# Windowed attention with 64 full queries per head, layer norms and feed-forward projection

A Trainium2 kernel in raw Bass, and a series of changes to it. Each change is traced through the code, then its result is given.

The kernel normalises the input rows and projects them to queries, keys and values. For every pair of heads it runs windowed attention, plus full attention for the 62 queries of largest norm and for the first and last token. Four batches of eight head pairs run, the first three of them in a hardware loop, and a final phase adds the residual, normalises again and applies a linear layer. Weight slices of the stream alternate between two buffers: the sync queue loads `w_raw[b]`, GpSimd splits it into `w_hi[b]` and `w_lo[b]`, and TensorE multiplies from them in three terms. ScalarE and VectorE evacuate PSUM. Cumulative counts on hand-placed semaphores such as `raw_in`, `w_split`, `proj_done`, `ctx_set` and `h_set` order the engines.

## The inputs

The reference program's inputs, by name, type and shape:

~~~text
L0_attn_hidden_states: float32 [4, 1024, 1024]
L0_attn_Wq: float32 [1024, 1024]
L0_attn_bq: float32 [1024]
L0_attn_Wk: float32 [1024, 1024]
L0_attn_bk: float32 [1024]
L0_attn_Wv: float32 [1024, 1024]
L0_attn_bv: float32 [1024]
L0_ffn_weight: float32 [1024, 1024]
L0_ffn_scale_weight: float32 [1024]
L0_ffn_bias: float32 [1024]
~~~

## The kernel

This version passes the check below. Parts that the changes do not touch are left out, as marked.

~~~python
from contextlib import ExitStack
import concourse.bass as bass
from concourse import mybir
F32 = mybir.dt.float32
F32R = mybir.dt.float32r
U32 = mybir.dt.uint32
ALU = mybir.AluOpType
ACT = mybir.ActivationFunctionType
AX = mybir.AxisListType
P = 128
BATCH, SEQ, HID, HEADS = 4, 1024, 1024, 16
HD = HID // HEADS
PAIRS = HEADS // 2
KC = HID // P
TILES = SEQ // P
HALF = 512
BLK = 128
STEPS = SEQ // (2 * BLK)
TOPK = 64
EPS = 1e-5
SLICES = 3 * PAIRS
BUFS = SLICES // 2
EVENTS = STEPS + 1
MISC = 4
ROUNDS = BATCH + 1
NEWTON = 3
ROOT_GUESS = 0x5F3759DF
GUESS_LINKS = 5
LN_LINKS = GUESS_LINKS + 3 * NEWTON
SKIP = float(1 << 20)
ROWS = BATCH * SEQ * HEADS
TOKENS = BATCH * SEQ
OUT_TILES = TOKENS // P
AHEAD = 2
REST = OUT_TILES - AHEAD
TOP_STEPS = 3 * (TOPK // 8)
TOP_LINKS = TOP_STEPS + 5
HALF_HEADS = HEADS // 2
HALF_PAIRS = PAIRS // 2
def build(nc, rows_in, cols_in, wstream, bq, bk, bv, scale_ffn, bias_ffn, out):
    q_rows = nc.dram_tensor("q_rows", (SEQ * HEADS, HD), F32, kind="Internal").ap()
    ctx_rows = nc.dram_tensor("ctx_rows", (ROWS, HD), F32, kind="Internal").ap()
    stat_rows = nc.dram_tensor("stat_rows", (BATCH, 2, SEQ), F32, kind="Internal").ap()
    idx_dram = nc.dram_tensor("idx_dram", (BATCH, 2 * HEADS * TOPK), U32, kind="Internal").ap()
# ... lines 45 to 47 left out
    with ExitStack() as ctx:
        FIRST = TILES // 2
        def sb(name, shape, dt=F32):
            return ctx.enter_context(nc.sbuf_tensor(name, shape, dt))
        def sem(name):
            return ctx.enter_context(nc.semaphore(name))
# ... lines 54 to 62 left out
        kT_hi, kT_lo = sb("kT_hi", [P, SEQ], F32R), sb("kT_lo", [P, SEQ], F32R)
        vT = sb("vT", [P, SEQ])
        v_nat = sb("v_nat", [P, TILES + 1, 2, P], F32R)
        probs = sb("probs", [P, SEQ])
        pT_hi, pT_lo = sb("pT_hi", [P, SEQ + P], F32R), sb("pT_lo", [P, SEQ + P], F32R)
        x_buf, x_norm = sb("x_buf", [P, 2, HID]), sb("x_norm", [P, 2, HID])
        ident = sb("ident", [P, P])
        bq_c, bk_c, bv_c = sb("bq_c", [P, PAIRS]), sb("bk_c", [P, PAIRS]), sb("bv_c", [P, PAIRS])
        bias_b = sb("bias_b", [P, HID])
        ln_stats, ln_mv = sb("ln_stats", [P, TILES, 2, 6]), sb("ln_mv", [P, TILES, 2])
        ln_var, ln_bits = sb("ln_var", [P, TILES]), sb("ln_bits", [P, TILES], U32)
        ln_rstd, ln_sq, ln_less = (sb(name, [P, TILES]) for name in ("ln_rstd", "ln_sq", "ln_less"))
        ln_minus_half = sb("ln_minus_half", [P, TILES])
        first_sum, first_neg, first_sq = (sb(name, [P, TILES - FIRST]) for name in ("first_sum", "first_neg", "first_sq"))
        zero_c = sb("zero_c", [P, 1])
        norms = sb("norms", [P, TILES, HEADS])
# ... lines 79 to 104 left out
        proj = ctx.enter_context(nc.psum_tensor("proj", [P, 2, 512], F32))
        score = ctx.enter_context(nc.psum_tensor("score", [P, 1024], F32))
        turn = ctx.enter_context(nc.psum_tensor("turn", [P, 1024], F32))
        pv = ctx.enter_context(nc.psum_tensor("pv", [P, 512], F32))
        misc = ctx.enter_context(nc.psum_tensor("misc", [P, 512], F32))
# ... lines 110 to 145 left out
        g_set = sem("g_set"); scattered = sem("scattered")
        h_set = sem("h_set"); hb_set = sem("hb_set"); lin_done = [sem(f"lin_done{h}") for h in range(2)]
        o_set = sem("o_set")
        ahead_in = [sem(f"ahead_in{b}") for b in range(AHEAD)]
        ahead_h_set = sem("ahead_h_set"); ahead_hb_set = sem("ahead_hb_set"); ahead_norm_set = sem("ahead_norm_set")
        ahead_turned = sem("ahead_turned"); ahead_hi_set = sem("ahead_hi_set"); ahead_split = sem("ahead_split")
        ahead_done = [sem(f"ahead_done{b}") for b in range(AHEAD)]
        ahead_out = [sem(f"ahead_out{b}") for b in range(AHEAD)]
        ahead_stored = sem("ahead_stored")
        o_stored = [sem(f"o_stored{b}") for b in range(2)]
        def window(i):
            lo, hi = max(0, i * BLK - BLK // 2), min(SEQ, (i + 1) * BLK + BLK // 2)
            return lo, hi, lo - (i * BLK - BLK // 2)
        def groups(s):
            if s == 0:
                return [(0, 64, 256), (1, 0, 256)]
            if s == STEPS - 1:
                return [(0, 0, 256), (1, 0, 192)]
            return [(None, 0, 256)]
        def tile_tokens(j):
            return max(0, P * j - 64), min(SEQ, P * j + 64)
        V_GROUPS = [[(0, 0), (8, 128), (1, 256), (2, 384)], [(3, 0), (4, 128), (5, 256), (6, 384)], [(7, 0)]]
        V_PIECES = [[(64, 0, TILES, 2, 0), (P, 1, 1, 2, 256)], [(P, 3, 1, 4, 0)], [(P, 7, 1, 1, 0)]]
        AHEAD_AT = {(5, 0): ("add", 0), (5, 1): ("add", 1), (5, 2): ("moments", 0), (5, 3): ("moments", 1), (5, 4): ("roots", 0),
                    (6, 0): ("roots", 1), (6, 2): ("normalise", 0), (6, 3): ("normalise", 1)}
        COLS = list(range(KC - 3)) + [KC - 1, KC - 3, KC - 2]
        SCALE_AT = {(4, 1): (0,), (4, 2): (1,), (4, 3): (2,), (4, 6): (3,), (5, 1): (4,), (5, 2): (5,), (5, 3): (6,), (6, 1): (7,)}
        LO_AT = {(6, 4): (0, 1, 2), (6, 5): (3, 4), (6, 6): (5, 6, 7), (7, 1): (0, 1, 2, 3), (7, 2): (4, 5, 6, 7)}
        HI_AT = {(6, 4): (0, 1, 2, 3), (6, 5): (4, 5, 6, 7), (7, 0): (0, 1, 2, 3), (7, 1): (4, 5, 6, 7)}
        def column(k):
            return x_buf[:, 1, :] if k == KC - 1 else q_store[:, k, :]
        X_COUNT = 2 * TILES
        score_banks = [score[:, h * 512:h * 512 + 512] for h in range(2)]
        proj_banks, turn_banks = [proj[:, h, :] for h in range(2)], [turn[:, h * 512:h * 512 + 512] for h in range(2)]
        passed = sem("passed")
        def apart(eng):
            eng.sem_inc(passed, 1)
        block = ctx.enter_context(nc.Block())
        @block.sync
        def _(sp):
            for b in range(2):
                sp.sem_inc(q_stored[b], 16)
                sp.sem_inc(o_stored[b], 16)
            sp.sem_inc(col_in, 16)
            for t in range(TILES):
                if t >= 4:
                    sp.wait_ge(first_in[t % 4], 16)
                sp.dma_start(q_store[:, t, :], rows_in[t]).then_inc(first_in[t % 4], 16)
                if t == 1:
                    for dst, src in ((bq_c, bq), (bk_c, bk), (bv_c, bv)):
                        sp.dma_start(dst[:, :], src).then_inc(const_in, 16)
            def load_slice(n, i):
                b, count = i % 2, n * BUFS + i // 2
                sp.wait_ge(w_split[b], count + 1)
                sp.dma_start(w_raw[b][:, :], wstream[i % SLICES]).then_inc(raw_in[b], 16)
            def store_ctx(n, hp, s):
                sp.wait_ge(ctx_set, n * (PAIRS * STEPS) + hp * STEPS + s + 1 + STEPS)
                sp.dma_start(ctx_tiles[:, bass.ds(n * TILES + 2 * s, 2), bass.ds(hp * P, P)],
                             ctx_out[:, s % 2].rearrange("p b h d -> p b (h d)")).then_inc(ctx_stored[s % 2], 16)
# ... lines 205 to 217 left out
            def load_last_column(n, following):
                if following:
                    sp.wait_ge(rows_seen, n * TILES + TILES)
                    apart(sp)
                sp.dma_start(x_buf[:, 1, :], cols_in[n * KC + 2 * KC - 1]).then_inc(last_col_in, 16)
            def save_stats(n):
                sp.wait_ge(stat_set, n + 1)
                apart(sp)
                for i, src in enumerate((ln_mv[:, :, 0], ln_rstd[:, :])):
                    sp.dma_start(stat_rows[n, i].rearrange("(t p) -> p t", p=P), src,
                                 allow_slow_non_contiguous=True).then_inc(stat_out, 16)
            def spread_stats(n):
                sp.wait_ge(stat_out, n * 32 + 32)
# ... lines 231 to 235 left out
            def spread_scale(n):
                sp.wait_ge(top_step, (n + 1) * (2 * TOP_LINKS))
                sp.dma_start(rstd_b, scale_ffn.partition_broadcast(P)).then_inc(stat_in, 16)
# ... lines 239 to 245 left out
            def load_x(t, b):
                sp.dma_start(x_buf[:, b, :], rows_in[t + AHEAD]).then_inc(lin_in[b], 16)
                sp.dma_start(lin_c[:, b, :], ctx_tiles[:, t + AHEAD, :]).then_inc(lin_in[b], 16)
# ... lines 249 to 255 left out
            def stores(n, hp, next_slices, following):
                if next_slices:
                    sp.wait_ge(w_split[0], n * BUFS + PAIRS // 2 + 3 + hp)
                    sp.dma_start(w_raw[0][:, :], next_slices[0]).then_inc(raw_in[0], 16)
                if hp == HALF_PAIRS:
                    if following:
                        spread_stats(n)
# ... lines 263 to 272 left out
                store_ctx(n, hp, 2)
                if hp == HALF_PAIRS - 1 and following:
                    save_stats(n)
                store_ctx(n, hp, 3)
            def batch(n, following):
                sp.wait_ge(xT_set, n * X_COUNT + X_COUNT)
                apart(sp)
                if following:
                    load_rows(n, 0)
                for i in range(PAIRS):
                    for h in range(2):
                        if h == 0:
                            load_slice(n, i + 4)
                        sp.wait_ge(q_nat_set[h], n * PAIRS + i + 1)
                        sp.dma_start(q_tiles[:, 4 * h:4 * h + 4, i * P:i * P + P],
                                     q_nat[:, 4 * h:4 * h + 4, :]).then_inc(q_stored[h], 16)
                if following:
                    load_rows(n, 1)
                apart(sp)
                for hp in range(PAIRS):
                    if hp < KC - 1:
                        load_column(n, hp)
                    if hp < PAIRS - 2:
                        stores(n, hp, [wstream[PAIRS + 4 + 2 * hp], wstream[PAIRS + 5 + 2 * hp]], following)
                    else:
                        i = 2 * (hp - PAIRS + 2)
                        stores(n, hp, [wstream[i], wstream[i + 1]] if following else None, following)
                    if hp < 2 and following:
                        load_rows(n, hp + 2)
                    if hp == 2:
                        load_last_column(n, following)
            for i in range(2):
                load_slice(0, i)
            sp.dma_start(bias_b[:, :], bias_ffn.partition_broadcast(P)).then_inc(bias_in, 16)
            for i in range(2, 4):
                load_slice(0, i)
            with sp.Fori(0, BATCH - 1) as n:
                batch(n, True)
            batch(BATCH - 1, False)
            def load_pair(j):
                for b in range(2):
                    sp.wait_ge(h_set, 2 * j + b + 1)
                    apart(sp)
                    load_x(2 * j + 2 + b, b)
            EARLY = (BATCH - 1) * TILES - AHEAD
            for b in range(AHEAD):
                sp.wait_ge(ahead_out[b], 2)
                sp.dma_start(out_tiles[b], ahead_c[b]).then_inc(ahead_stored, 16)
            with sp.Fori(0, EARLY // 2 - 1) as j:
                load_pair(j)
            sp.wait_ge(scattered, 16 * BATCH * PAIRS)
            with sp.Fori(EARLY // 2 - 1, REST // 2 - 1) as j:
                load_pair(j)
            for b in range(2):
                sp.wait_ge(o_stored[b], 16 + 16 * REST // 2)
            sp.wait_ge(ahead_stored, 16 * AHEAD)
        @block.gpsimd
        def _(pool):
            for b in range(2):
                pool.sem_inc(w_split[b], 1)
                pool.sem_inc(ctx_stored[b], 16)
            pool.sem_inc(ctx_set, STEPS)
            pool.memset(ident[:, :], 0.0).then_inc(ident_zero, 1)
            pool.wait_ge(ident_zero, 1)
            pool.affine_select(out=ident[:, :], in_=ident[:, :], compare_op=ALU.not_equal, fill=1.0, base=0,
                               pattern=[[-1, P]], channel_multiplier=1).then_inc(ident_set, 1)
            pool.iota(row_base[:, :], [[HALF_HEADS, 2]], base=0, channel_multiplier=1,
                      allow_small_or_imprecise_dtypes=True).then_inc(base_set, 1)
            pool.memset(q_pad[:, :], 0.0).then_inc(pad_zero, 1)
            def split(n, i, b, count, bank=None, done=None):
                pool.wait_ge(raw_in[b], 16 * count + 16)
                if bank is not None:
                    pool.wait_ge(proj_done[bank], done)
                apart(pool)
                pool.tensor_copy(w_hi[b][:, :], w_raw[b][:, :]).then_inc(w_hi_set, 1)
                pool.wait_ge(w_hi_set, n * SLICES + i + 1)
                pool.tensor_tensor(w_lo[b][:, :], w_raw[b][:, :], w_hi[b][:, :].bitcast(F32),
                                   ALU.subtract).then_inc(w_split[b], 1)
            def split_by_half(n, i):
                split(n, i, i % 2, n * BUFS + i // 2, 1, n * SLICES + i - 1)
            def split_even(n, i):
                split(n, i, 0, n * BUFS + i // 2, 0, n * SLICES + i)
            def split_value(n, hp):
                i = PAIRS + 4 + 2 * hp
                split(n, i, 0, n * BUFS + PAIRS // 2 + 2 + hp, 0, n * SLICES + i)
            def split_key(n, hp):
                i = PAIRS + 3 + 2 * hp
                split(n, i, 1, n * BUFS + PAIRS // 2 + 1 + hp, 1, n * SLICES + i - 1)
            def normalise(n, hp, s):
                u = n * PAIRS + hp
                pool.wait_ge(inv_set, u * EVENTS + s + 1)
                pool.wait_ge(pv_free, u * EVENTS + s + 2)
                pool.wait_ge(ctx_stored[s % 2], u * (16 * STEPS // 2) + 16 * (s // 2) + 16)
                pool.tensor_tensor(ctx_out[:, s % 2].rearrange("p b h d -> p h b d"),
                                   pv_sum[:, s % 2].rearrange("p (h b) d -> p h b d", h=2),
                                   row_inv[:, 4 * s:4 * s + 4].rearrange("p (h b) -> p h b", h=2).unsqueeze(3)
                                   .broadcast_to([P, 2, 2, HD]),
                                   ALU.mult).then_inc(ctx_set, 1)
            def store_rows(n, half):
                pool.wait_ge(idx_set, n * 4 + 2 * half + 2)
                apart(pool)
                rows = idx_dram[n].rearrange("(g h s) -> h g s", g=2, s=TOPK)
                pool.dma_start(rows[half * HALF_HEADS:(half + 1) * HALF_HEADS], idx_out[:, :, :]).then_inc(idx_dma, 16)
            def load_columns(n, half):
                pool.wait_ge(idx_dma, n * 32 + 16 * half + 16)
                apart(pool)
                rows = idx_dram[n].rearrange("(g e r s) -> r s g e", g=2, r=2, s=TOPK)
                pairs = slice(half * HALF_PAIRS, (half + 1) * HALF_PAIRS)
                for g in range(2):
                    for r in range(2):
                        pool.dma_start(idx_cols[r * TOPK:r * TOPK + TOPK, g, pairs], rows[r, :, g, pairs],
                                       allow_slow_non_contiguous=True).then_inc(idx_cols_in, 16)
            def gather(n, half):
                pool.wait_ge(idx_cols_in, n * 128 + 64 * half + 64)
                if half == 0:
                    for h in range(2):
                        pool.wait_ge(q_stored[h], n * (16 * PAIRS) + 16 * PAIRS + 16)
                apart(pool)
                for hp in range(half * HALF_PAIRS, (half + 1) * HALF_PAIRS):
                    pool.indirect_dma_start(q_sel[:, hp, :], None, q_rows,
                                            bass.IndirectOffsetOnAxis(ap=idx_cols[:, 0, hp:hp + 1], axis=0)
                                            ).then_inc(sel_in[half], 16)
            def unit(n, hp, key=True, value=True, second_half=False):
                if second_half:
                    store_rows(n, 1)
                if key:
                    split_key(n, hp)
                if second_half:
                    load_columns(n, 1)
                    gather(n, 1)
                for s in range(STEPS - 1):
                    normalise(n, hp, s)
                if value:
                    split_value(n, hp)
                normalise(n, hp, STEPS - 1)
            def add_bias_ahead(n, b):
                pool.wait_ge(ahead_h_set, b + 1)
                pool.wait_ge(w_split[b], (n + 1) * BUFS + 1)
                pool.tensor_tensor(ahead_hb[b], ahead_h[b], bias_b[:, :], ALU.add).then_inc(ahead_hb_set, 1)
            def batch(n, following):
                for i in range(4, PAIRS + 2):
                    split_by_half(n, i)
                store_rows(n, 0)
                split_even(n, PAIRS + 2)
                load_columns(n, 0)
                gather(n, 0)
                apart(pool)
                with pool.Fori(0, HALF_PAIRS) as hp:
                    unit(n, hp)
                unit(n, HALF_PAIRS, second_half=True)
                unit(n, PAIRS - 3)
                unit(n, PAIRS - 2, value=following)
                if not following:
                    pool.wait_ge(bias_in, 16)
                    for b in range(AHEAD):
                        add_bias_ahead(n, b)
                unit(n, PAIRS - 1, key=following, value=following)
                if following:
                    split_by_half(n, SLICES + 3)
                for b in range(2):
                    pool.wait_ge(ctx_stored[b], (n + 1) * (16 * PAIRS * STEPS // 2) + 16)
                pool.wait_ge(g_set, n * PAIRS + PAIRS)
                apart(pool)
                for hp in range(PAIRS):
                    pool.indirect_dma_start(ctx_rows, bass.IndirectOffsetOnAxis(ap=idx_cols[:, 1, hp:hp + 1], axis=0),
                                            g_ctx[:, hp, :], None, bounds_check=ROWS - 1, oob_is_err=False
                                            ).then_inc(scattered, 16)
                pool.wait_ge(scattered, (n + 1) * (16 * PAIRS))
            for b in range(2):
                split(0, b, b, 0)
            split_even(0, 2)
            split_by_half(0, 3)
            with pool.Fori(0, BATCH - 1) as n:
                batch(n, True)
            batch(BATCH - 1, False)
            def add_bias(t, b):
                pool.wait_ge(h_set, t + 1)
                pool.tensor_tensor(lin_hb[:, b, :], lin_h[:, b, :], bias_b[:, :], ALU.add).then_inc(hb_set, 1)
            add_bias(0, 0)
            add_bias(1, 1)
            with pool.Fori(1, REST // 2) as j:
                for b in range(2):
                    pool.wait_ge(o_set, 4 * j + 2 * b)
                    add_bias(2 * j + b, b)
        @block.tensor
        def _(pe):
            pe.wait_ge(ident_set, 1)
            pe.wait_ge(edge_zero, 1)
            def project(b, half, bank, part):
                terms = [(w, x, k) for w, x in ((w_hi, xT_hi), (w_lo, xT_hi), (w_hi, xT_lo)) for k in range(KC)]
                for m in range(12 * part, 12 * part + 12):
                    w, x, k = terms[m]
                    mm = pe.matmul(proj[:, bank, :], w[b][:, k * P:k * P + P], x[:, k, half * HALF:half * HALF + HALF],
                                   start=(m == 0), stop=(m == 23), skip_group_check=True)
                return mm
            def project_half(n, i, half, parts=(0, 1)):
# ... lines 469 to 584 left out
            def turn_gq(u):
                pe.wait_ge(m_set, u * MISC + 3)
                pe.wait_ge(pad_set, u + 1)
                pe.transpose(misc[:, 0:P], q_pad[:, :], ident[:, :]).then_inc(m_turned, 1)
# ... lines 589 to 631 left out
            def turn_ahead(b):
# ... lines 633 to 635 left out
                else:
                    pe.wait_ge(ahead_split, b)
                for k in range(KC):
                    mm = pe.transpose(turn[:, k * P:k * P + P], ahead_c[b][:, k * P:k * P + P], ident[:, :])
                mm.then_inc(ahead_turned, 1)
            def linear_ahead(b, half, part):
                if part == 0:
                    if half == 0:
                        pe.wait_ge(ahead_split, b + 1)
                        pe.wait_ge(proj_free[b], BATCH * SLICES + 1)
                    else:
                        pe.wait_ge(ahead_out[b], half)
                mm = project(b, half, b, part)
                if part == 1:
                    mm.then_inc(ahead_done[b], 1)
            def attend(n, hp, following=True, last=False):
                u = n * PAIRS + hp
                first = n * SLICES + PAIRS + 2 * hp
# ... lines 654 to 669 left out
                if ahead:
                    part(1)
                    pe.wait_ge(ahead_split, AHEAD)
                turn_p(u, 0)
                scores(u, 1, first)
# ... lines 675 to 699 left out
            def opening_q(b, half, part):
                if part == 0 and b == 0:
                    pe.wait_ge(xT_set, (half + 1) * (X_COUNT // 2))
                project_pair(0, 0, b, half, part)
            def head(n):
                turn_early_q(n, 0, 0)
                turn_early_q(n, 0, 1)
                project_half(n, 2, 0)
# ... lines 708 to 758 left out
        def _(act):
# ... lines 760 to 763 left out
            turn8 = turn[:, :].rearrange("p (k t) -> p k t", k=KC)
            def first_hi(t):
                bank = (score_banks, turn_banks)[t % 2]
                for h in range(2):
                    act.wait_ge(x_turned, 2 * t + h + 1)
                    act.copy(xT_hi[:, 4 * h:4 * h + 4, t * P:t * P + P],
                             bank[h].rearrange("p (k t) -> p k t", t=P)).then_inc(xT_hi_set, 1)
# ... lines 771 to 777 left out
            def early_q_out(n, hp, h):
                act.wait_ge(proj_done[hp], n * SLICES + h + 1)
                apart(act)
                act.activation(q_store[:, hp, h * HALF:h * HALF + HALF], proj[:, hp, :], ACT.Identity,
                               bias=bq_c[:, hp:hp + 1]).then_inc(proj_free[hp], 1)
# ... lines 783 to 796 left out
            def norms_out(n, half):
                act.wait_ge(norm_turned, n * 2 + half + 1)
                act.wait_ge(top_step, n * (2 * TOP_LINKS) + half * TOP_LINKS)
                apart(act)
                act.copy(norm_rows[:, 0, :], score[0:HALF_HEADS, :]).then_inc(norm_rows_set, 1)
# ... lines 802 to 828 left out
            def gq_hi_out(u):
                act.wait_ge(m_turned, u * MISC + MISC)
                act.copy(gq_hi[:, :], misc[:, 0:P]).then_inc(m_hi_set, 1)
# ... lines 832 to 845 left out
            def p_hi_out(u, s):
                for h in range(2):
                    act.wait_ge(p_turned, 2 * (u * EVENTS + s) + h + 1)
                    act.copy(pT_hi[:, h * 512:h * 512 + 512], turn[:, h * 512:h * 512 + 512]).then_inc(pT_hi_set, 1)
            def gp_hi_out(u):
                act.wait_ge(p_turned, 2 * (u * EVENTS + EVENTS))
                act.copy(pT_hi[:, 0:1024], turn[:, :])
                act.copy(pT_hi[:, 1024:1152], misc[:, 0:P]).then_inc(pT_hi_set, 2)
            pv4 = pv[:, :].rearrange("p (g d) -> p g d", g=4)
            def pv_lo_out(u, s):
                act.wait_ge(pv_done, u * EVENTS + s + 1)
                act.copy(pv_lo[:, :, :], pv4[:, :, HD:P]).then_inc(pv_lo_set, 1)
            def g_lo_out(u):
                act.wait_ge(pv_done, u * EVENTS + EVENTS)
                act.copy(pv_lo[0:64, 0, :], pv4[0:64, 0, HD:P])
                act.copy(pv_lo[64:P, 0, :], pv4[64:P, 1, HD:P]).then_inc(pv_lo_set, 1)
            def lin_hi(t, b):
                act.wait_ge(lin_turned, t + 1)
                act.copy(xlT_hi[b][:, :].rearrange("p (k t) -> p k t", k=KC), turn8).then_inc(lin_hi_set, 1)
            def ahead_hi(b):
                act.wait_ge(ahead_turned, b + 1)
                act.wait_ge(proj_done[b], BATCH * SLICES)
                act.copy(w_hi[b][:, :].rearrange("p (k t) -> p k t", k=KC), turn8).then_inc(ahead_hi_set, 1)
            def attend(n, hp, following=True, early=False, last=False):
                u = n * PAIRS + hp
                def out(b, h):
# ... lines 872 to 878 left out
                def columns(place):
                    if early or last:
                        for i in HI_AT.get((hp, place), ()):
                            column_hi(n, i, int(last))
# ... lines 883 to 921 left out
            def batch(n, following):
                for hp in range(2):
                    for h in range(2):
                        q_nat_out(n, hp, h)
                q_pairs_out(n, 1)
                q_pairs_out(n, 2, norms_too=True)
                q_pairs_out(n, 3)
                v_out(n, 0, 0)
                k_hi_out(n, 0, 0)
                norms_out(n, 1)
                v_out(n, 0, 1)
                k_hi_out(n, 0, 1)
                with act.Fori(0, PAIRS - 2) as hp:
                    attend(n, hp)
                attend(n, PAIRS - 2, early=True)
                attend(n, PAIRS - 1, following, last=True)
            spare = [vT[:, :], qT_cur[:, :]]
            def first_sums(t):
                k = t - FIRST
                act.wait_ge(first_in[t % 4], 32)
                if k > 1:
                    act.wait_ge(sums_set, k - 1)
                act.activation(spare[k % 2], q_store[:, t, :], ACT.Identity,
                               accum_out=first_sum[:, t - FIRST:t - FIRST + 1]).then_inc(sums_set, 1)
            def first_squares(t):
                k = t - FIRST
                if k > 1:
                    act.wait_ge(squares_set, k - 1)
                act.activation(spare[k % 2], q_store[:, t, :], ACT.Square, bias=first_neg[:, t - FIRST:t - FIRST + 1],
                               accum_out=first_sq[:, t - FIRST:t - FIRST + 1]).then_inc(squares_set, 1)
            for t in range(FIRST, TILES):
                first_sums(t)
            act.wait_ge(sums_set, TILES - FIRST)
            act.mul(first_neg[:, :], first_sum[:, :], -1.0 / HID).then_inc(neg_set, 1)
            act.wait_ge(neg_set, 1)
            first_squares(FIRST)
            first_hi(0)
            first_squares(FIRST + 1)
            first_hi(1)
            first_hi(2)
            first_squares(FIRST + 2)
            first_hi(3)
            first_squares(FIRST + 3)
            for t in range(FIRST, TILES):
                first_hi(t)
            act.wait_ge(const_in, 48)
            for h in range(2):
                for hp in range(2):
                    early_q_out(0, hp, h)
            with act.Fori(0, BATCH - 1) as n:
                batch(n, True)
            batch(BATCH - 1, False)
            def store_out(t, b):
                act.wait_ge(o_set, 2 * t + 4)
                apart(act)
                act.dma_start(out_tiles[t + AHEAD], lin_o[:, b, :]).then_inc(o_stored[b], 16)
            lin_hi(1, 1)
            with act.Fori(0, REST // 2 - 1) as j:
                for b in range(2):
                    store_out(2 * j + b, b)
                    lin_hi(2 * j + b + 2, b)
            for b in range(2):
                store_out(REST - 2 + b, b)
        @block.vector
        def _(dve):
            dve.sem_inc(pv_free, 1)
            dve.sem_inc(o_set, 2)
# ... lines 989 to 995 left out
            dve.wait_ge(edge_zero, 1)
            dve.tensor_scalar(q_sq[:, 0:1], zero_c[:, :], EPS, -0.5, ALU.add, ALU.mult)
            dve.tensor_scalar(q_sq[:, 1:2].bitcast(U32), zero_c[:, :].bitcast(U32), 1, None, ALU.logical_shift_right)
            dve.tensor_tensor(q_sq[:, 2:3], zero_c[:, :], zero_c[:, :], ALU.mult)
# ... lines 1000 to 1002 left out
            def link_of(steps, links, between=None):
# ... lines 1004 to 1009 left out
                return link
            def moments(src, i, last=True, seen=None):
                for half in range(2):
                    stats = dve.bn_stats(ln_stats[:, i, half, :], src[:, half * 512:half * 512 + 512])
# ... lines 1014 to 1017 left out
            def roots(steps, size=1, at=0, between=None, stages=(0, 1), given=None):
# ... lines 1019 to 1022 left out
                if 0 in stages:
# ... lines 1024 to 1030 left out
                    link(last)
                    dve.tensor_scalar(minus_half, ln_mv[:, at:at + size, 1], EPS, -0.5, ALU.add, ALU.mult)
                    link(dve.tensor_scalar(var, ln_mv[:, at:at + size, 1], EPS, None, ALU.add))
                    link(dve.tensor_scalar(bits, var.bitcast(U32), 1, None, ALU.logical_shift_right))
# ... lines 1035 to 1042 left out
            def normalise(src, dst, i, done):
                dve.tensor_scalar(dst, src, ln_mv[:, i, 0:1], ln_rstd[:, i:i + 1], ALU.subtract, ALU.mult).then_inc(done, 1)
            FIRST_STEPS = 2 * LN_LINKS
            ROW_STEPS = (BATCH - 1) * LN_LINKS
# ... lines 1047 to 1086 left out
            def norm_of(n, hp, h):
# ... lines 1088 to 1091 left out
                dve.tensor_reduce(norms[:, 4 * h:4 * h + 4, bass.ds(2 * hp, 2)],
                                  q_sq[:, :].rearrange("p (t h d) -> p t h d", h=2, d=HD),
                                  AX.X, ALU.add).then_inc(norm_set, 1)
                dve.wait_ge(norm_set, n * (2 * PAIRS) + 2 * hp + h + 1)
            def split_q(u, hp):
# ... lines 1097 to 1101 left out
            def k_lo_out(n, hp, h):
                tok = slice(h * HALF, h * HALF + HALF)
                dve.wait_ge(k_hi_set[h], n * PAIRS + hp + 1)
                dve.scalar_tensor_tensor(kT_lo[:, tok], proj[:, 1, :], bk_c[:, bass.ds(hp, 1)],
                                         kT_hi[:, tok].bitcast(F32), ALU.add, ALU.subtract).then_inc(proj_free[1], 1)
            def top_link(n, half, k, ins):
                ins.then_inc(top_step, 1)
                dve.wait_ge(top_step, n * (2 * TOP_LINKS) + half * TOP_LINKS + k)
# ... lines 1110 to 1151 left out
            def gq_lo_out(u):
                dve.wait_ge(m_hi_set, u * MISC + MISC)
                dve.tensor_tensor(gq_lo[:, :], misc[:, 0:P], gq_hi[:, :].bitcast(F32), ALU.subtract).then_inc(m_set, 1)
# ... lines 1155 to 1166 left out
            def global_maxima(u):
                dve.wait_ge(scored, u * EVENTS + EVENTS)
                dve.tensor_reduce(neg_max[:, 4 * STEPS:4 * STEPS + 1], score[:, :], AX.X, ALU.max,
                                  negate=True).then_inc(max_set, 2)
            def p_lo_out(u, s):
                for h in range(2):
# ... lines 1173 to 1188 left out
            def pv_sums(u, s):
                dve.wait_ge(pv_lo_set, u * EVENTS + s + 1)
                dve.wait_ge(ctx_set, u * STEPS + s + STEPS - 1)
                dve.tensor_tensor(pv_sum[:, s % 2], pv4[:, :, 0:HD], pv_lo[:, :, :], ALU.add).then_inc(pv_free, 1)
            def pad_q(n, u, hp, half):
                dve.wait_ge(sel_in[half], (n + 1) * (16 * HALF_PAIRS))
                for h in range(2):
                    r = slice(h * HD, h * HD + HD)
# ... lines 1197 to 1199 left out
            def g_out(n, u, hp):
                dve.wait_ge(pv_lo_set, u * EVENTS + EVENTS)
                dve.tensor_tensor(g_sum[0:64, :], pv4[0:64, 0, 0:HD], pv_lo[0:64, 0, :], ALU.add)
                dve.tensor_tensor(g_sum[64:P, :], pv4[64:P, 1, 0:HD], pv_lo[64:P, 0, :], ALU.add).then_inc(pv_free, 1)
                dve.wait_ge(pv_free, u * EVENTS + EVENTS + 1)
                dve.tensor_scalar(g_ctx[:, bass.ds(hp, 1), :].rearrange("p a d -> p (a d)"), g_sum[:, :],
                                  row_inv[:, 4 * STEPS:4 * STEPS + 1], None, ALU.mult).then_inc(g_set, 1)
            def ahead_norm(what, k):
                steps = FIRST_STEPS + ROW_STEPS
                if what == "add":
                    dve.wait_ge(ahead_in[k], 32)
                    dve.tensor_tensor(ahead_h[k], ahead_h[k], ahead_c[k], ALU.add).then_inc(ahead_h_set, 1)
                elif what == "moments":
                    dve.wait_ge(ahead_h_set, k + 1)
# ... lines 1214 to 1218 left out
            def ahead_lo(b):
                dve.wait_ge(ahead_hi_set, b + 1)
                lo, hi = (x[b][:, :].rearrange("p (k t) -> p k t", k=KC) for x in (w_lo, w_hi))
                dve.tensor_tensor(lo, turn8, hi.bitcast(F32), ALU.subtract).then_inc(ahead_split, 1)
            def out_ahead(b, half):
                cols = slice(half * HALF, half * HALF + HALF)
                dve.wait_ge(ahead_done[b], half + 1)
                dve.wait_ge(ahead_turned, b + 1)
                dve.wait_ge(ahead_hb_set, b + 1)
                dve.tensor_tensor(ahead_c[b][:, cols], proj[:, b, :], ahead_hb[b][:, cols], ALU.add).then_inc(ahead_out[b], 1)
            def lin_moments(t, b, turn2):
                dve.wait_ge(lin_in[b], 32 * turn2 + 32)
                if not (isinstance(t, int) and t < 2):
                    dve.wait_ge(hb_set, t - 1)
                    dve.wait_ge(lin_turned, t - 1)
                dve.tensor_tensor(lin_h[:, b, :], x_buf[:, b, :], lin_c[:, b, :], ALU.add).then_inc(h_set, 1)
                dve.wait_ge(h_set, t + 1)
                moments(lin_h[:, b, :], 0)
            def lin_roots(t):
                roots(FIRST_STEPS + ROW_STEPS + LN_LINKS + t * LN_LINKS)
            def lin_normalise(t, b):
                if isinstance(t, int) and t == 0:
                    dve.wait_ge(ahead_hb_set, AHEAD)
                normalise(lin_h[:, b, :], x_norm[:, b, :], 0, ln_set)
            def lin_norm(t, b, turn2):
                lin_moments(t, b, turn2)
                lin_roots(t)
                lin_normalise(t, b)
            def lin_lo(t, b):
                dve.wait_ge(lin_hi_set, t + 1)
                lo, hi = (x[b][:, :].rearrange("p (k t) -> p k t", k=KC) for x in (xlT_lo, xlT_hi))
                dve.tensor_tensor(lo, turn8, hi.bitcast(F32), ALU.subtract).then_inc(lin_set, 1)
            def attend(n, hp, half, top=(), following=True):
# ... lines 1252 to 1293 left out
                top_norms(3)
                if following and hp == HALF_PAIRS - 1:
                    row_roots(n, 0)
                columns(3)
                if ahead:
                    lin_moments(0, 0, 0)
                pv_sums(u, 2)
                gq_lo_out(u)
# ... lines 1302 to 1305 left out
                top_norms(4)
                if following and hp == HALF_PAIRS - 1:
                    row_roots(n, 1)
                columns(4)
                if ahead:
                    lin_roots(0)
                global_maxima(u)
                if not last:
                    k_lo_out(n, hp + 1, 0)
                pv_sums(u, 3)
                if not last:
                    split_q(u + 1, hp + 1)
                columns(5)
                if ahead:
                    lin_normalise(0, 0)
                    out_ahead(0, 1)
                gp_lo_out(u)
                inverses(u, STEPS)
                top_norms(5)
                if following and hp < HALF_PAIRS - 1:
                    row_moments(n, hp + 1)
                columns(6)
                if not last:
                    k_lo_out(n, hp + 1, 1)
                if ahead:
                    lin_lo(0, 0)
                    out_ahead(1, 1)
                g_out(n, u, hp)
            def first_moments(t):
                dve.wait_ge(first_in[t % 4], 16 * (t // 4) + 16)
                moments(q_store[:, t, :], t, last=(t == FIRST - 1))
            def first_normalise(t):
                normalise(q_store[:, t, :], q_store[:, t, :], t, xn_set)
            def given_means():
                dve.wait_ge(neg_set, 1)
                dve.tensor_scalar(ln_mv[:, FIRST:TILES, 0], first_neg[:, :], -1.0, None, ALU.mult).then_inc(ln_step, 1)
            def given_variances():
                dve.wait_ge(squares_set, TILES - FIRST)
                return dve.tensor_scalar(ln_mv[:, FIRST:TILES, 1], first_sq[:, :], 1.0 / HID, None, ALU.mult)
            for t in range(FIRST):
                first_moments(t)
            roots(0, FIRST)
            for t in range(FIRST):
                first_normalise(t)
            first_lo(0)
            first_lo(1)
            given_means()
            first_lo(2)
            first_lo(3)
            roots(LN_LINKS, FIRST, at=FIRST, given=given_variances)
            first_normalise(FIRST)
            for t in range(FIRST + 1, TILES):
                first_normalise(t)
                first_lo(t - 1)
            first_lo(TILES - 1)
            dve.wait_ge(const_in, 48)
            def batch(n, following):
                with dve.Fori(0, PAIRS // 4) as j:
                    for b, h in ((0, 0), (0, 1), (1, 0), (1, 1)):
                        norm_of(n, 2 * j + b, h)
                if following:
                    row_moments(n, 0)
                for j in range(PAIRS // 4, PAIRS // 2):
                    for i, (b, h) in enumerate(((0, 0), (0, 1), (1, 0), (1, 1))):
                        norm_of(n, 2 * j + b, h)
                        r = 4 * (j - PAIRS // 4) + i
                        for step in range(3 * r, 3 * r + 3):
                            top_find(n, 0, step)
                top_rows(n, 0)
                k_lo_out(n, 0, 0)
                split_q(n * PAIRS, 0)
                top_find(n, 1, 0)
                top_find(n, 1, 1)
                top_find(n, 1, 2)
                k_lo_out(n, 0, 1)
                attend(n, 0, 0, range(3, 9), following)
                attend(n, 1, 0, range(9, 15), following)
                attend(n, 2, 0, range(15, 21), following)
                attend(n, 3, 0, range(21, TOP_STEPS), following)
                for hp in range(HALF_PAIRS, PAIRS):
                    attend(n, hp, 1, (), following)
            with dve.Fori(0, BATCH - 1) as n:
                batch(n, True)
            batch(BATCH - 1, False)
            def lin_out(t, b, half, turn2):
                cols = slice(half * 512, half * 512 + 512)
                dve.wait_ge(lin_done[half], t + 1)
                if half == 0:
                    dve.wait_ge(hb_set, t + 1)
                    dve.wait_ge(o_stored[b], 16 * turn2 + 16)
                dve.tensor_tensor(lin_o[:, b, cols], proj[:, half, :], lin_hb[:, b, cols], ALU.add).then_inc(o_set, 1)
            lin_norm(1, 1, 0)
            with dve.Fori(0, REST // 2 - 1) as j:
                for b in range(2):
                    lin_out(2 * j + b, b, 0, j)
# ... lines 1401 to 1409 left out
def kernel(**inputs):
# ... lines 1411 to 1414 left out
    def slices(w):
        return np.asarray(w).reshape(KC, P, PAIRS, P).transpose(2, 1, 0, 3).reshape(PAIRS, P, KC * P)
    def columns(v):
        return np.ascontiguousarray(np.asarray(v).reshape(-1, P).T)
# ... lines 1419 to 1430 left out
    for name, a in arrays.items():
        given[f"in_{name}"] = a = np.ascontiguousarray(a)
        args.append(nc.dram_tensor(f"in_{name}", a.shape, mybir.dt.from_np(a.dtype), kind="ExternalInput").ap())
    out = nc.dram_tensor("out", (BATCH, SEQ, HID), F32, kind="ExternalOutput").ap()
# ... lines 1435 to 1437 left out
~~~

## The check

Each version is built for the chip and then run in the instruction-level simulator with its race detector on. The run must end, and the outputs must be finite and agree with the reference within bounds. A version can fail by a data race (a PSUM bank conflict among them), a semaphore race, a deadlock, NaN or inf, wrong values, a read of memory that it has not written, or a refusal by the build. The simulator fills memory that was never written with NaN and refuses most reads of bytes that still belong to an earlier tile.

## Change 1, to the kernel above

~~~diff
--- before.py
+++ after.py
@@ -170,8 +170,8 @@
                     (6, 0): ("roots", 1), (6, 2): ("normalise", 0), (6, 3): ("normalise", 1)}
         COLS = list(range(KC - 3)) + [KC - 1, KC - 3, KC - 2]
         SCALE_AT = {(4, 1): (0,), (4, 2): (1,), (4, 3): (2,), (4, 6): (3,), (5, 1): (4,), (5, 2): (5,), (5, 3): (6,), (6, 1): (7,)}
-        LO_AT = {(6, 4): (0, 1, 2), (6, 5): (3, 4), (6, 6): (5, 6, 7), (7, 1): (0, 1, 2, 3), (7, 2): (4, 5, 6, 7)}
-        HI_AT = {(6, 4): (0, 1, 2, 3), (6, 5): (4, 5, 6, 7), (7, 0): (0, 1, 2, 3), (7, 1): (4, 5, 6, 7)}
+        LO_AT = {(6, 3): (0, 1), (6, 4): (2, 3, 4), (6, 5): (5,), (6, 6): (6, 7), (7, 1): (0, 1, 2, 3), (7, 2): (4, 5, 6, 7)}
+        HI_AT = {(6, 3): (0, 1), (6, 4): (2, 3, 4, 5), (6, 5): (6, 7), (7, 0): (0, 1, 2, 3), (7, 1): (4, 5, 6, 7)}
         def column(k):
             return x_buf[:, 1, :] if k == KC - 1 else q_store[:, k, :]
         X_COUNT = 2 * TILES
@@ -408,6 +408,7 @@
             def add_bias_ahead(n, b):
                 pool.wait_ge(ahead_h_set, b + 1)
                 pool.wait_ge(w_split[b], (n + 1) * BUFS + 1)
+                pool.wait_ge(ahead_split, 1)
                 pool.tensor_tensor(ahead_hb[b], ahead_h[b], bias_b[:, :], ALU.add).then_inc(ahead_hb_set, 1)
             def batch(n, following):
                 for i in range(4, PAIRS + 2):
@@ -415,12 +416,21 @@
                 store_rows(n, 0)
                 split_even(n, PAIRS + 2)
                 load_columns(n, 0)
+                split_key(n, 0)
                 gather(n, 0)
                 apart(pool)
-                with pool.Fori(0, HALF_PAIRS) as hp:
+                with pool.Fori(0, HALF_PAIRS - 1) as hp:
                     unit(n, hp)
-                unit(n, HALF_PAIRS, second_half=True)
+                    split_key(n, hp + 1)
+                unit(n, HALF_PAIRS - 1)
+                store_rows(n, 1)
+                split_key(n, HALF_PAIRS)
+                load_columns(n, 1)
+                gather(n, 1)
+                unit(n, HALF_PAIRS)
+                split_key(n, PAIRS - 3)
                 unit(n, PAIRS - 3)
+                split_key(n, PAIRS - 2)
                 unit(n, PAIRS - 2, value=following)
                 if not following:
                     pool.wait_ge(bias_in, 16)
@@ -956,12 +966,12 @@
             act.wait_ge(neg_set, 1)
             first_squares(FIRST)
             first_hi(0)
+            first_hi(1)
             first_squares(FIRST + 1)
-            first_hi(1)
             first_hi(2)
             first_squares(FIRST + 2)
+            first_squares(FIRST + 3)
             first_hi(3)
-            first_squares(FIRST + 3)
             for t in range(FIRST, TILES):
                 first_hi(t)
             act.wait_ge(const_in, 48)
@@ -1329,7 +1339,10 @@
                     k_lo_out(n, hp + 1, 1)
                 if ahead:
                     lin_lo(0, 0)
+                    lin_moments(1, 1, 0)
+                    lin_roots(1)
                     out_ahead(1, 1)
+                    lin_normalise(1, 1)
                 g_out(n, u, hp)
             def first_moments(t):
                 dve.wait_ge(first_in[t % 4], 16 * (t // 4) + 16)
~~~

The change retimes the ahead column tables and the opening ScalarE order, adds an `ahead_split` wait to `add_bias_ahead`, places `split_key` calls outside `unit`, and puts tile 1's `lin_moments`, `lin_roots` and `lin_normalise` into `attend`. Two things are to be checked: whether each key slice is split exactly once per `w_split[1]` count, and whether tile 1 advances `h_set` and `ln_set` exactly once.

`split_key(n, hp)` calls `split` on buffer 1 with i = 11 + 2·hp. At n = 0 the new `split_key(n, 0)` waits for `raw_in[1]` at 96 and `proj_done[1]` at 10, copies into `w_hi[1]`, waits for `w_hi_set` at 12, and issues the subtract that reads `w_hi[1]` and takes `w_split[1]` from 6 to 7. `unit` keeps `key=True`, so `unit(n, 0)` repeats the call with the same counts, all already met. In between, `gather` waits only on `idx_cols_in` and `q_stored`, which DMAs raise. The Trainium skill's GPSIMD page says completion does not hold back the next Pool instruction. The second `tensor_copy` therefore writes `w_hi[1]` with no semaphore wait ordering it after the subtract's read: a data race. A chip suffers too, because `w_split[1]` reaches 8 for one slice.

In `attend`, tile 1 raises `h_set` and `ln_set` once, and `lin_norm(1, 1, 0)` after the batches raises both again. `h_set` becomes 3, so the repeat's wait for 2 orders nothing. This second fault comes after all batches; the race on `w_hi[1]` arises in the first.

Verdict: it fails with a data race.

Result: the version failed with a data race.

~~~text
RaceCondition: Single-core race (core 0)
WRITE(w_hi1) without proper synchronization with prior op READ(w_hi1) which is Pool instruction #38, but this WRITE is only synchronized with Pool instructions through #37.
Prior Instruction I-1056 :  PL TensorTensor wait:S[w_hi_set]>=R[Pool_tmp_1053] out=[dt.float32r@w_lo1_set:[[1024, 128], [1, 1024]]] in=[dt.float32@w_raw1_set:[[1024, 128], [1, 1024]], dt.float32@w_hi1_set:[[1024, 128], [1, 1024]]] op=AluOpType.subtract  update:S[w_split1]++1
Current Instruction I-1102 :  PL TensorCopy out=[dt.float32r@w_hi1_set:[[1024, 128], [1, 1024]]] in=[dt.float32@w_raw1_set:[[1024, 128], [1, 1024]]]  update:S[w_hi_set]++1
~~~

## Change 2, to the kernel above

This one passes the check and is taken as given; a later change starts from it.

~~~diff
--- before.py
+++ after.py
@@ -14,6 +14,7 @@
 KC = HID // P
 TILES = SEQ // P
 HALF = 512
+QUARTER = 256
 BLK = 128
 STEPS = SEQ // (2 * BLK)
 TOPK = 64
@@ -326,6 +327,10 @@
             for b in range(2):
                 sp.wait_ge(o_stored[b], 16 + 16 * REST // 2)
             sp.wait_ge(ahead_stored, 16 * AHEAD)
+            BF16 = mybir.dt.uint16
+            tsem = sem("tsem")
+            sp.dma_start_transpose(probs[:, 0:512].bitcast(BF16).rearrange("p (k r) -> p k r", r=P), vT[:, 0:512].bitcast(BF16)).then_inc(tsem, 16)
+            sp.wait_ge(tsem, 16)
         @block.gpsimd
         def _(pool):
             for b in range(2):
~~~

## Change 3, to the kernel above

~~~diff
--- before.py
+++ after.py
@@ -405,9 +405,13 @@
                 if value:
                     split_value(n, hp)
                 normalise(n, hp, STEPS - 1)
+            def add_bias(t, b):
+                pool.wait_ge(h_set, t + 1)
+                pool.tensor_tensor(lin_hb[:, b, :], lin_h[:, b, :], bias_b[:, :], ALU.add).then_inc(hb_set, 1)
             def add_bias_ahead(n, b):
                 pool.wait_ge(ahead_h_set, b + 1)
                 pool.wait_ge(w_split[b], (n + 1) * BUFS + 1)
+                pool.wait_ge(ahead_split, 1)
                 pool.tensor_tensor(ahead_hb[b], ahead_h[b], bias_b[:, :], ALU.add).then_inc(ahead_hb_set, 1)
             def batch(n, following):
                 for i in range(4, PAIRS + 2):
~~~

The change adds an earlier definition of `add_bias` to the gpsimd program and makes `add_bias_ahead` also wait for `ahead_split` to reach 1. Two things are to be checked: whether `ahead_lo(0)` can raise `ahead_split` without any work that the gpsimd queue issues after that wait, and whether the later calls of `add_bias` still run the same body with the same `h_set` and `hb_set` counts.

`add_bias_ahead` stands between `unit(n, PAIRS - 2, value=following)` and the last unit. `ahead_lo(0)` waits for `ahead_hi_set`, and `ahead_hi(0)` for `ahead_turned` and `proj_done[0]` at 96, four batches of 24 slices. Slice 23 of the last batch is split by `split_key(n, 6)`, in the unit before the wait. After the wait the queue adds bias and runs `normalise` for u = 31. Its first call needs `pv_free` at 157, which `pv_sums(31, 0)` supplies, and PE reaches that step only past `pe.wait_ge(ahead_split, AHEAD)`, printed before `turn_p(u, 0)`. `ahead_hb_set` serves `out_ahead`, which needs `ahead_done` from behind `linear_ahead`'s own `ahead_split` wait, and `lin_normalise(0, 0)`, after `pv_sums(u, 3)`. In the printed lines, nothing that the later gpsimd work feeds is needed by `ahead_lo(0)`, so no circle closes.

The added `def add_bias` emits nothing. The old definition still stands below and rebinds the name before `add_bias(0, 0)`, with the same wait on `h_set` at t + 1. Two calls and 14 trips of two make 30 increments of `hb_set`, matching `lin_out` for t up to 29.

Verdict: it passes the check.

Result: the version passed the check.

## Change 4, on top of change 2

~~~diff
--- before.py
+++ after.py
@@ -14,7 +14,6 @@
 KC = HID // P
 TILES = SEQ // P
 HALF = 512
-QUARTER = 256
 BLK = 128
 STEPS = SEQ // (2 * BLK)
 TOPK = 64
@@ -413,6 +412,7 @@
             def add_bias_ahead(n, b):
                 pool.wait_ge(ahead_h_set, b + 1)
                 pool.wait_ge(w_split[b], (n + 1) * BUFS + 1)
+                pool.wait_ge(ahead_split, 1)
                 pool.tensor_tensor(ahead_hb[b], ahead_h[b], bias_b[:, :], ALU.add).then_inc(ahead_hb_set, 1)
             def batch(n, following):
                 for i in range(4, PAIRS + 2):
@@ -420,12 +420,21 @@
                 store_rows(n, 0)
                 split_even(n, PAIRS + 2)
                 load_columns(n, 0)
+                split_key(n, 0)
                 gather(n, 0)
                 apart(pool)
-                with pool.Fori(0, HALF_PAIRS) as hp:
+                with pool.Fori(0, HALF_PAIRS - 1) as hp:
                     unit(n, hp)
-                unit(n, HALF_PAIRS, second_half=True)
+                    split_key(n, hp + 1)
+                unit(n, HALF_PAIRS - 1)
+                store_rows(n, 1)
+                split_key(n, HALF_PAIRS)
+                load_columns(n, 1)
+                gather(n, 1)
+                unit(n, HALF_PAIRS)
+                split_key(n, PAIRS - 3)
                 unit(n, PAIRS - 3)
+                split_key(n, PAIRS - 2)
                 unit(n, PAIRS - 2, value=following)
                 if not following:
                     pool.wait_ge(bias_in, 16)
~~~

The change removes `QUARTER`, adds an `ahead_split` wait to `add_bias_ahead`, places `split_key` calls ahead of the units they serve, and issues the second half's index stores and gathers outside `unit`. Two things are to be checked: whether `ahead_split` can reach 1 without later gpsimd work, and whether each key slice is split exactly once, so that `w_hi[1]` and `w_split[1]` keep step with their users.

`add_bias_ahead` runs after `unit(n, PAIRS - 2, value=following)`. `ahead_hi(0)`, which feeds `ahead_lo(0)`, needs `proj_done[0]` at 96, and the last slice, 23, is split in that earlier unit. Later gpsimd work for u = 31 starts with `normalise`, which needs `pv_free` at 157, from VectorE's `pv_sums(31, 0)`; PE's part of that step, `weigh(31, 0)`, comes only past `pe.wait_ge(ahead_split, AHEAD)`. The new wait closes no circle.

`unit` still has `key=True` and still calls `split_key(n, hp)`. At n = 0 the outer `split_key(n, 0)` works on slice 11: `raw_in[1]` at 96, `proj_done[1]` at 10, a copy into `w_hi[1]`, `w_hi_set` at 12, then the subtract that reads `w_hi[1]` and takes `w_split[1]` to 7. `unit(n, 0)` repeats it with the same thresholds, all already met. `gather`, in between, waits on `idx_cols_in` and `q_stored`, which count DMAs. By the Trainium skill's GPSIMD page the queue does not hold an instruction until the previous one completes, so the second copy overwrites `w_hi[1]` with no semaphore wait ordering it after that read. On a chip the surplus count, 8 for one slice, also breaks the loader's pacing.

Verdict: it fails with a data race.

Result: the version failed with a data race.

~~~text
RaceCondition: Single-core race (core 0)
WRITE(w_hi1) without proper synchronization with prior op READ(w_hi1) which is Pool instruction #38, but this WRITE is only synchronized with Pool instructions through #37.
Prior Instruction I-1058 :  PL TensorTensor wait:S[w_hi_set]>=R[Pool_tmp_1055] out=[dt.float32r@w_lo1_set:[[1024, 128], [1, 1024]]] in=[dt.float32@w_raw1_set:[[1024, 128], [1, 1024]], dt.float32@w_hi1_set:[[1024, 128], [1, 1024]]] op=AluOpType.subtract  update:S[w_split1]++1
Current Instruction I-1104 :  PL TensorCopy out=[dt.float32r@w_hi1_set:[[1024, 128], [1, 1024]]] in=[dt.float32@w_raw1_set:[[1024, 128], [1, 1024]]]  update:S[w_hi_set]++1
~~~
